# A change to a kernel

A Trainium2 kernel in raw Bass. Each change is traced through the code before it is run; then its result is given, and at the end why.

## The inputs

From the reference program:

~~~python
kernel_name = 'mk_adaln_d1_jaxref_r8_5b7c06'
~~~

The reference program's inputs, by name, type and shape:

~~~text
L0_attn_u: float32 [32, 256, 128]
L0_attn_pre_norm_w: float32 [128]
L0_attn_in_proj_w: float32 [384, 128]
L0_attn_short_w: float32 [384, 1, 3]
L0_attn_short_b: float32 [384]
L0_attn_log_poles: float32 [128, 16, 1]
L0_attn_residues: float32 [128, 16]
L0_attn_D_skip: float32 [128]
L0_attn_out_proj_w: float32 [128, 128]
L0_attn_post_norm_w: float32 [128]
L0_attn_l1_w: float32 [336, 128]
L0_attn_l2_w: float32 [336, 128]
L0_attn_l3_w: float32 [128, 336]
L0_ffn_gate_w: float32 [2, 128]
L0_ffn_w1: float32 [2, 128, 512]
L0_ffn_b1: float32 [2, 512]
L0_ffn_w2: float32 [2, 512, 128]
L0_ffn_b2: float32 [2, 128]
L0_ffn_sw1: float32 [128, 512]
L0_ffn_sb1: float32 [512]
L0_ffn_sw2: float32 [512, 128]
L0_ffn_sb2: float32 [128]
L0_c: float32 [32, 128]
L0_wmod: float32 [128, 768]
~~~

## The kernel

This version passes the check below. Parts that the changes do not touch are left out, as marked.

~~~python
from contextlib import ExitStack
import concourse.bass as bass
from concourse import mybir
F32 = mybir.dt.float32
F32R = mybir.dt.float32r
BF16 = mybir.dt.bfloat16
ALU = mybir.AluOpType
ACT = mybir.ActivationFunctionType
ds = bass.ds
P = 128
LN_EPS = 1e-5
RMS_EPS = 1e-6
TILES = 4
GT = TILES * P
def pack_columns(widths):
    at, out = 0, {}
    for name, w in widths:
        out[name] = (at, at + w)
        at += w
    return out, at
def setup_columns(batch, poles, length):
    return pack_columns([("cT", batch), ("residues", poles), ("log_poles", poles), ("d_skip", 1),
                         ("short_w", 9), ("short_b", 3), ("pre_w", 1), ("post_w", 1), ("gate", 2),
                         ("ident", P), ("time", length)])
def weight_columns(hidden):
    return pack_columns([("out", P), ("up_b", 3 * hidden // P)])
def split_columns(ff, hidden):
    return pack_columns([("l1", ff), ("l2", ff), ("up", 3 * hidden), ("gate", P)])
def adaln_block(nc, x, setup, wmod, win, weights, downs, raw, l3w, rows, out, batch, length, poles, ff, hidden):
    TOK = batch * length
    NG = TOK // GT
    NT = TOK // P
    SEQ = GT // length
    FFC = 3
    FW = ff // FFC
    HC = hidden // P
    UP = 3 * hidden // P
    CG = 8
    NCG = P // CG
    PARTS = 3
    REG = PARTS * CG * NT
    HW = 3 * P
    SLOTS = 5
    EARLY = SLOTS - 1
    HALF = CG // 2
    LAST = NCG - 1
# ... lines 47 to 51 left out
    MOD = 7
    RING = 4
    with ExitStack() as ctx:
        def sb(name, shape, dt=F32):
            return ctx.enter_context(nc.sbuf_tensor(name, shape, dt))
        def sem(name):
            return ctx.enter_context(nc.semaphore(name))
        bank = [ctx.enter_context(nc.psum_tensor(f"bank{i}", [P, 512], F32)) for i in range(8)]
        filt_dram = nc.dram_tensor("filter_parts", [P, PARTS * HW], BF16)
        mod_dram = nc.dram_tensor("modulation", [batch, 5 * P], F32)
# ... lines 62 to 80 left out
        with ExitStack() as early:
            def sb1(name, width, dt=F32):
                return early.enter_context(nc.sbuf_tensor(name, [P, width], dt))
            toep_early = sb1("toep_early", EARLY * 2 * half_w, BF16)
            with ExitStack() as phase1_only:
                def sb0(name, width, dt=F32):
                    return phase1_only.enter_context(nc.sbuf_tensor(name, [P, width], dt))
# ... lines 88 to 105 left out
        def C(name):
            return cst[:, sc[name][0]:sc[name][1]]
        def W(name):
            return w_sb[:, wc[name][0]:wc[name][1]]
        ident = C("ident")
        P1_LAG = 4
        wmod_at = TOK - raw_w - 6 * P
        filt_at = wmod_at - 3 * length - PARTS * HW // 2
        filt, filt_r, time = (x2T[:, filt_at + i * length:filt_at + (i + 1) * length] for i in range(3))
        filt_p = x2T[:, wmod_at - PARTS * HW // 2:wmod_at].bitcast(BF16)
        assert filt_at >= GT
        decay = [y_all[:, i * length:(i + 1) * length] for i in range(poles)]
        mod_at = poles * length
        mod_sb = y_all[0:batch, mod_at:mod_at + MOD * P]
        bias2 = y_all[0:batch, mod_at + MOD * P:mod_at + (MOD + 3) * P]
        sign = y_all[0:batch, mod_at + (MOD + 3) * P:mod_at + (MOD + 5) * P]
        taps_row = y_all[:, mod_at + (MOD + 5) * P:mod_at + (MOD + 11) * P]
        win_sb = y_all[:, mod_at + (MOD + 11) * P:mod_at + (MOD + 14) * P]
        raw_sb = x2T[:, TOK - raw_w:TOK]
        wmod_sb = x2T[:, TOK - raw_w - 6 * P:TOK - raw_w]
        names = """down_in setup_in time_in wmod_in win_in raw_in w_in x_in0 x_in1 x_in2 rows_in mod_out filt_out silu mod_mm mod_a mod_b mod_c mod_ready
        half_set decay_done filt_acc filt_zero filt_sum filt_d filt_1 filt_2 filt_3 filt_ready win_scaled w_hi_s w_lo_s gate_set
        mod1_in bn1 mvar1 veps1 rstd1_s cent_s h_s sumsq1_s meps1 rms1_s hnorm_s trh hT_s z_s zx2_s acc_s x2_s tap1 conv_s
        xvT_s trx xv1_s rest_s xv2_s rest_free
        conv_mm y_act y_dve
        yc_s trY yx_s up_mm up_act up_dve outp y2_s sumsq2 meps2 rms2 znorm_s trZ zT_hi zT_lo l3_mm xu_g xu_s ag_s xn_s
        gT_mm gT_s wd_hi wd_lo lo_dve lo_pool down_s ffoT_s trO g_now_s
        bn2 mvar2 veps2 rstd2_s cent2_s h2_s trH h2T_hi h2T_lo router x1_s x0_s fin
        xin_in mod3_in stored""".split()
        S = {n: sem(n) for n in names}
        toep_in = [sem(f"toep_in{i}") for i in range(2 * SLOTS)]
        passed = {str(e.engine): sem(f"passed{i}") for i, e in enumerate((nc.scalar, nc.vector, nc.gpsimd))}
        def toeplitz_half(i):
            t, at = (toep_early, i) if i < 2 * EARLY else (toep_late, i - 2 * EARLY)
            return t[:, at * half_w:(at + 1) * half_w]
        block = ctx.enter_context(nc.Block())
# ... lines 142 to 145 left out
        def hold(engine, name, value):
            engine.wait_ge(S[name], value)
            engine.sem_inc(passed[str(engine.engine)], 1)
        def tok(s, j):
            return res[:, ds(s * GT + j * P, P)]
        def group(s):
            return res[:, ds(s * GT, GT)]
        def by_channel(ap):
            return ap.rearrange("p (j g c) -> p g c j", j=TILES, c=CG)
        def packed(ap):
            return ap.rearrange("p (g c j) -> p g c j", j=TILES, c=CG)
        def xv_part(n, s):
            v = xv[:, :].rearrange("p (g q) -> p g q", q=REG)[:, :, n * CG * NT:(n + 1) * CG * NT]
            return v.rearrange("p g (c t) -> p g c t", t=NT)[:, :, :, ds(s * TILES, TILES)]
        def y_group(s):
            v = y_all.rearrange("p (g q) -> p g q", q=REG // 2)[:, :, 0:CG * NT]
            return v.rearrange("p g (c t) -> p g c t", t=NT)[:, :, :, ds(s * TILES, TILES)]
        def mod_rows(first, count, s):
            v = mod_dram.ap()[ds(s * SEQ, SEQ), first * P:(first + count) * P]
            return bass.AP(tensor=v.tensor, offset=v.offset, ap=[[0, P]] + [list(d) for d in v.ap])
        def mod_tile(t, row, rows, b):
            at = (b * rows + row) * P
            return t[:, at:at + P]
        def per_sequence(t, row, rows):
            v = t[:, :].rearrange("p (b r c) -> p b r c", b=SEQ, r=rows)[:, :, row:row + 1, :]
            return v.to_broadcast([P, SEQ, TILES // SEQ, P])
        def tiles(ap):
            return ap.rearrange("p (b q c) -> p b q c", b=SEQ, c=P)
        def phase1(engine, step, setup_part=None):
            for s in range(P1_LAG):
                step(s, s % 2)
                if setup_part:
                    setup_part(s)
            with engine.Fori(P1_LAG // 2, NG // 2) as h:
                step(h * 2, 0, True)
                step(h * 2 + 1, 1, True)
            for s in range(NG, NG + P1_LAG):
                step(s, s % 2)
        def split_by_dve(g):
            return isinstance(g, int) and g >= NG - 2
        def split_rest(engine, g):
            engine.wait_ge(S["rest_s"], g + 2)
            engine.tensor_copy(xv_part(1, g), packed(rest[:, :])).then_inc(S["xv2_s"], 1)
            engine.wait_ge(S["xv2_s"], g + 1)
            engine.tensor_tensor(xv_part(2, g), packed(rest[:, :]), xv_part(1, g), ALU.subtract).then_inc(S["rest_free"], 1)
        def z_bank(n, odd_step, lag):
            return bank[(1, 5)[(odd_step + lag) % 2] + n]
        def has(s, g_lag, loop):
            return loop or 0 <= s - g_lag < NG
        def phase3(engine, step):
            step(0, True, False)
            step(1, True, True)
            with engine.Fori(2, NG) as s:
                step(s, True, True, done=True)
            step(NG, False, True, done=True)
        CB = bank[3:8]
        Y_ACT, Y_DVE = (SLOTS + 1) // 2, SLOTS // 2
        def all_y(engine):
            engine.wait_ge(S["y_act"], NCG // SLOTS * Y_ACT + 2)
            engine.wait_ge(S["y_dve"], NCG // SLOTS * Y_DVE + 1)
        def copy_y(engine, s):
            engine.tensor_copy(by_channel(yc[:, :]), y_group(s)).then_inc(S["yc_s"], 1)
        BEFORE = 7
        MLP = 2 * FFC
        KS = UP + MLP
        UB = bank[4:8]
        L3B = (bank[0], bank[2])
        SQT = TILES // SEQ
        DVE_FULL = (1, 2, 3, 4, 5)
        LO_POOL = (9,)
        def ffn_place(k):
            return k if k < BEFORE else k + MLP
        FFN_PLACES = [ffn_place(k) for k in range(UP)]
        MLP_PLACES = [BEFORE + j for j in range(MLP)]
        ALL = sorted(FFN_PLACES + MLP_PLACES)
        BY_ACT = set(FFN_PLACES + MLP_PLACES[0::2])
        BY_DVE = set([ffn_place(k) for k in DVE_FULL] + MLP_PLACES[1::2])
        def places(s):
            if isinstance(s, int) and s == 0:
                return MLP_PLACES
            return FFN_PLACES if isinstance(s, int) and s == NG else ALL
        def count(kind, s, q):
            here = sum(1 for i in places(s) if i in kind and i <= q)
            if isinstance(s, int) and s == 0:
                return here
            return sum(1 for i in MLP_PLACES if i in kind) + (s - 1) * len(kind) + here
        def filled(s, q):
            return count(set(ALL), s, q)
        def same_bank_before(s, q):
            here = [i for i in places(s) if i < q and i % 4 == q % 4]
            if here:
                return s, here[-1]
            if isinstance(s, int) and s == 0:
                return None
            return s - 1, [i for i in places(s - 1) if i % 4 == q % 4][-1]
        def slot_used(s, k):
            return (s - 1) * UP + k - RING + 1
        LO_DVE = [k for k in range(UP) if k not in LO_POOL]
        def ring(t, k):
            return t[:, (k % RING) * GT:(k % RING + 1) * GT]
        def low_of_hidden(engine, s, k):
            engine.wait_ge(S["up_act"], count(BY_ACT, s, ffn_place(k)))
            engine.tensor_tensor(ring(hid_lo, k), ring(hid, k), ring(hid_hi, k).bitcast(F32),
                                 ALU.subtract).then_inc(S["lo_pool" if k in LO_POOL else "lo_dve"], 1)
        @block.sync
        def _(sp):
            def row_copies(dst, first, count, partitions):
                src = bass.AP(tensor=rows.tensor, offset=first * P, ap=[[0, partitions], [1, count * P]])
                sp.dma_start(dst, src).then_inc(S["rows_in"], 16)
            sp.dma_start(cst[:, :], setup[:, 0:setup_w - length]).then_inc(S["setup_in"], 16)
            sp.dma_start(wmod_sb, wmod).then_inc(S["wmod_in"], 16)
            sp.dma_start(time, setup[:, setup_w - length:]).then_inc(S["time_in"], 16)
            row_copies(bias2, 0, 3, batch)
            row_copies(taps_row, 3, 6, P)
            sp.dma_start(win_sb, win).then_inc(S["win_in"], 16)
            sp.dma_start(res3[:, 0:P1_LAG * TILES, :], x_tok[:, 0:P1_LAG * TILES, :]).then_inc(S["x_in0"], 16)
            sp.dma_start(raw_sb, raw).then_inc(S["raw_in"], 16)
            sp.wait_ge(S["mod_ready"], 1)
            sp.dma_start(mod_dram.ap(), mod_sb[:, 0:5 * P]).then_inc(S["mod_out"], 16)
            sp.wait_ge(S["mod_out"], 16)
            sp.dma_start(mod1[:, :], mod_rows(0, 2, 0)).then_inc(S["mod1_in"], 16)
            def load_x(first, end, done):
                tiles_of = slice(first * TILES, end * TILES)
                sp.dma_start(res3[:, tiles_of, :], x_tok[:, tiles_of, :]).then_inc(S[done], 16)
            def load_mod1(s):
                sp.wait_ge(S["h_s"], s)
                sp.dma_start(mod1[:, :], mod_rows(0, 2, s)).then_inc(S["mod1_in"], 16)
            load_x(P1_LAG, 2 * P1_LAG, "x_in1")
            load_mod1(1)
            load_x(2 * P1_LAG, NG, "x_in2")
            load_mod1(2)
            sp.dma_start(w_sb[:, :], weights).then_inc(S["w_in"], 16)
            sp.dma_start(l3_sb[:, :], l3w).then_inc(S["w_in"], 16)
            sp.wait_ge(S["filt_ready"], 1)
            sp.dma_start(filt_dram.ap(), filt_p).then_inc(S["filt_out"], 16)
            load_mod1(3)
            sp.wait_ge(S["filt_out"], 16)
            def load_toeplitz(cg, slot, half):
                src = filt_dram.ap()[ds(cg * CG + half * HALF, HALF), 0:1]
                rows = bass.AP(tensor=src.tensor, offset=src.offset, ap=[[1, P], [HW, HALF * PARTS], [1, 2 * P]])
                dst = toeplitz_half(2 * slot + half).rearrange("p (r k) -> p r k", k=2 * P)
                sp.dma_start(dst, rows).then_inc(toep_in[2 * slot + half], 16)
# ... lines 288 to 297 left out
            def refill(r, slot):
                for h in range(2):
                    sp.wait_ge(S["conv_mm"], ((r - 1) * SLOTS + slot) * 2 + h + 1)
                    load_toeplitz(r * SLOTS + slot, slot, h)
# ... lines 302 to 305 left out
            sp.wait_ge(S["conv_mm"], 2 * LAST)
            sp.dma_start(down_raw, downs).then_inc(S["down_in"], 16)
            sp.dma_start(xin3, x_tok[:, 0:TILES, :]).then_inc(S["xin_in"], 16)
            sp.dma_start(mod3[:, :], mod_rows(2, 3, 0)).then_inc(S["mod3_in"], 16)
            def load(s):
                sp.wait_ge(S["xn_s"], SEQ * (s + 1))
                sp.dma_start(xin3, x_tok[:, ds((s + 1) * TILES, TILES), :]).then_inc(S["xin_in"], 16)
                sp.wait_ge(S["h2_s"], s + 1)
                sp.dma_start(mod3[:, :], mod_rows(2, 3, s + 1)).then_inc(S["mod3_in"], 16)
            def store(g):
                sp.wait_ge(S["fin"], g + 1)
                sp.dma_start(out_tok[:, ds(g * TILES, TILES), :], res3[:, ds(g * TILES, TILES), :]).then_inc(S["stored"], 16)
# ... lines 318 to 326 left out
        def _(act):
            act.wait_ge(S["setup_in"], 16)
            act.activation(silu_c[:, :], C("cT"), ACT.Silu).then_inc(S["silu"], 1)
            act.wait_ge(S["time_in"], 16)
            for n in range(poles):
                lp = C("log_poles")[:, n:n + 1]
                act.activation(decay[n], time, ACT.Exp, scale=lp).then_inc(S["decay_done"], 1)
            act.wait_ge(S["raw_in"], 16)
            l12, ups = slice(0, 2 * ff), slice(2 * ff, raw_w)
            act.activation(w_hi[:, l12], raw_sb[:, l12], ACT.Copy, scale=C("post_w"))
# ... lines 337 to 339 left out
            def step(s, odd, loop=False):
                if has(s, 2, loop):
                    hold(act, "rms1_s", s - 1)
                    if has(s, 3, loop):
                        hold(act, "trh", s - 2)
                    for j in range(TILES):
                        i = act.activation(hnorm[:, j * P:(j + 1) * P], tok(s - 2, j), ACT.Copy, scale=rms[:, j:j + 1])
                    i.then_inc(S["hnorm_s"], 1)
                if has(s, 2, loop):
                    act.wait_ge(S["trh"], s - 1)
                    act.activation(hT[odd][:, :], bank[0][:, :], ACT.Copy).then_inc(S["hT_s"], 1)
                if has(s, 1, loop):
                    hold(act, "h_s", s)
                    for j in range(TILES):
                        i = act.activation(bank[7][:, j * P:(j + 1) * P], tok(s - 1, j), ACT.Square, accum_out=sumsq[:, j:j + 1])
                    i.then_inc(S["sumsq1_s"], 1)
                if has(s, 3, loop):
                    for n, (k, dst, scale) in enumerate(((1, acc1, C("short_w")[:, 5:6]), (2, accv, 1.0))):
                        hold(act, "z_s", (s - 3) * 2 + n + 1)
                        if has(s, 4, loop):
                            hold(act, "xvT_s", s - 3)
                        act.activation(dst[:, :], z_bank(n, odd, 3)[:, :], ACT.Identity, scale=scale,
                                       bias=C("short_b")[:, k:k + 1]).then_inc(S["acc_s"], 1)
                if has(s, 3, loop):
                    hold(act, "zx2_s", s - 2)
                    act.activation(x2T[:, ds((s - 3) * GT, GT)], bank[3][:, :], ACT.Identity,
                                   bias=C("short_b")[:, 0:1]).then_inc(S["x2_s"], 1)
                if has(s, 4, loop):
                    hold(act, "trx", s - 3)
                    act.activation(xv_part(0, s - 4), by_channel(bank[4][:, :]), ACT.Copy).then_inc(S["xv1_s"], 1)
            def setup_part(s):
                if s == P1_LAG - 1:
                    act.wait_ge(S["mod_out"], 16)
                    act.wait_ge(S["filt_out"], 16)
                    act.wait_ge(S["win_scaled"], 1)
                    act.wait_ge(S["w_lo_s"], 1)
            phase1(act, step, setup_part)
            def put(cg, b):
                hold(act, "conv_mm", 2 * (cg + 1))
                act.activation(y_all[:, ds(cg * (REG // 2), CG * NT)], CB[b][:, :], ACT.Copy).then_inc(S["y_act"], 1)
            act.activation(gelu_warm[:, :], gate_diff[:, :], ACT.Gelu_apprx_tanh)
            act.sem_inc(S["y_act"], 1)
            with act.Fori(0, NCG // SLOTS) as r:
                for b in range(0, SLOTS, 2):
                    put(r * SLOTS + b, b)
            put(LAST, 0)
            act.wait_ge(S["w_in"], 32)
            act.wait_ge(S["down_in"], 16)
            act.activation(w_down[0][:, :], down_raw, ACT.Copy).then_inc(S["wd_hi"], 1)
            def relu(s, k):
                q = ffn_place(k)
                bias = W("up_b")[:, k:k + 1]
                if k in DVE_FULL:
                    act.wait_ge(S["up_dve"], count(BY_DVE, s, q))
                    act.activation(ring(hid_hi, k), ring(hid, k), ACT.Copy).then_inc(S["up_act"], 1)
                    return
                act.wait_ge(S["up_mm"], filled(s, q))
                if not (isinstance(s, int) and slot_used(s, k) <= 0):
                    act.wait_ge(S["down_s"], slot_used(s, k))
                act.activation(ring(hid, k), UB[q % 4][:, :], ACT.Relu, bias=bias)
                act.activation(ring(hid_hi, k), UB[q % 4][:, :], ACT.Relu, bias=bias).then_inc(S["up_act"], 1)
# ... lines 401 to 439 left out
                    for b in range(SEQ):
                        of_b = slice(b * length, (b + 1) * length)
                        i = act.activation(ffoT[:, of_b], bank[3][:, of_b], ACT.Identity, scale=g_now[:, 2 * b + 1:2 * b + 2],
                                           bias=g_now[:, 2 * b:2 * b + 1])
                    i.then_inc(S["ffoT_s"], 1)
            phase3(act, step3)
        @block.vector
        def _(dve):
            dve.wait_ge(S["setup_in"], 16)
            dve.tensor_tensor(gate_diff[:, :], C("gate")[:, 1:2], C("gate")[:, 0:1], ALU.subtract).then_inc(S["gate_set"], 1)
            dve.wait_ge(S["mod_mm"], 1)
            m = bank[5][0:batch, :]
            m2 = bank[6][0:batch, 0:2 * P]
            def row(n, count=1):
                return mod_sb[:, n * P:(n + count) * P]
            dve.wait_ge(S["rows_in"], 32)
            dve.tensor_scalar(row(0), m[:, P:2 * P], 1.0, None, ALU.add)
            dve.tensor_copy(row(1), m[:, 0:P])
            dve.tensor_scalar(row(3), m2[:, 0:P], 1.0, None, ALU.add)
            dve.tensor_copy(row(4), m[:, 3 * P:4 * P])
            dve.tensor_scalar(sign[:, 0:P], m[:, 2 * P:3 * P], 0.0, 2.0, ALU.is_ge, ALU.mult)
            dve.tensor_scalar(sign[:, P:2 * P], m2[:, P:2 * P], 0.0, 2.0, ALU.is_ge, ALU.mult)
            dve.tensor_copy(row(2), m[:, 2 * P:3 * P])
            dve.tensor_copy(row(6), m2[:, P:2 * P])
            dve.tensor_tensor(bias2[:, 0:P], bias2[:, 0:P], bias2[:, P:2 * P], ALU.add).then_inc(S["mod_a"], 1)
            dve.wait_ge(S["mod_a"], 1)
            dve.tensor_tensor(bias2[:, 0:P], bias2[:, 0:P], bias2[:, 2 * P:3 * P], ALU.add)
            dve.tensor_scalar(sign, sign, -1.0, None, ALU.add)
            for n in (2, 6):
                i = dve.scalar_tensor_tensor(row(n), row(n), -1.0, row(n), ALU.mult, ALU.max)
            i.then_inc(S["mod_b"], 1)
            dve.wait_ge(S["mod_b"], 1)
            for n, at_s in ((2, 0), (6, P)):
                i = dve.scalar_tensor_tensor(row(n), row(n), 0.25, sign[:, at_s:at_s + P], ALU.max, ALU.mult)
            i.then_inc(S["mod_c"], 1)
            dve.wait_ge(S["mod_c"], 1)
            dve.tensor_tensor(row(5), row(6), bias2[:, 0:P], ALU.mult).then_inc(S["mod_ready"], 1)
            acc = (filt, filt_r)
            for n in range(poles):
                dve.wait_ge(S["decay_done"], n + 1)
                r = C("residues")[:, n:n + 1]
                if n < 2:
                    dve.tensor_scalar(acc[n], decay[n], r, None, ALU.mult).then_inc(S["filt_acc"], 1)
                else:
                    dve.wait_ge(S["filt_acc"], n - 1)
                    dve.scalar_tensor_tensor(acc[n % 2], decay[n], r, acc[n % 2], ALU.mult, ALU.add).then_inc(S["filt_acc"], 1)
            dve.wait_ge(S["filt_acc"], poles)
            dve.tensor_tensor(filt, filt, filt_r, ALU.add).then_inc(S["filt_sum"], 1)
            dve.wait_ge(S["filt_sum"], 1)
            dve.tensor_tensor(filt[:, 0:1], filt[:, 0:1], C("d_skip"), ALU.add).then_inc(S["filt_d"], 1)
            def scale_win():
                dve.wait_ge(S["win_in"], 16)
                dve.wait_ge(S["rows_in"], 32)
                dve.tensor_scalar(win_x1[:, :], win_sb[:, P:2 * P], C("pre_w"), None, ALU.mult)
                for k in range(3):
                    for n, at_w in enumerate((0, 2 * P)):
                        at = (3 * n + k) * P
                        i = dve.scalar_tensor_tensor(win_taps[:, at:at + P], win_sb[:, at_w:at_w + P], C("pre_w"), taps_row[:, at:at + P],
                                                     ALU.mult, ALU.mult)
                i.then_inc(S["win_scaled"], 1)
                dve.wait_ge(S["gT_mm"], 1)
                for k in range(2):
                    i = dve.tensor_copy(gT[:, :].rearrange("p (b k) -> p k b", k=2)[:, k, :], bank[4][:, k * batch:(k + 1) * batch])
                i.then_inc(S["gT_s"], 1)
            def split_filter():
                taps = [filt_p[:, n * HW + P - 1:n * HW + P - 1 + length] for n in range(PARTS)]
                dve.wait_ge(S["filt_zero"], 1)
                dve.wait_ge(S["filt_d"], 1)
                dve.tensor_copy(taps[0], filt).then_inc(S["filt_1"], 1)
                dve.wait_ge(S["filt_1"], 1)
                dve.tensor_tensor(filt_r, filt, taps[0], ALU.subtract).then_inc(S["filt_2"], 1)
                dve.wait_ge(S["filt_2"], 1)
                dve.tensor_copy(taps[1], filt_r).then_inc(S["filt_3"], 1)
                dve.wait_ge(S["filt_3"], 1)
                dve.tensor_tensor(taps[2], filt_r, taps[1], ALU.subtract).then_inc(S["filt_ready"], 1)
            high = w_hi[:, :].bitcast(F32)
            def split_weights():
                dve.wait_ge(S["w_hi_s"], 1)
                dve.scalar_tensor_tensor(w_lo[:, 0:2 * ff], raw_sb[:, 0:2 * ff], C("post_w"), high[:, 0:2 * ff], ALU.mult, ALU.subtract)
                dve.scalar_tensor_tensor(w_lo[:, raw_w:], high[:, raw_w:], -1.0, gate_diff[:, :].to_broadcast([P, P]), ALU.mult, ALU.add)
                dve.tensor_tensor(w_lo[:, 2 * ff:raw_w], raw_sb[:, 2 * ff:], high[:, 2 * ff:raw_w], ALU.subtract).then_inc(S["w_lo_s"], 1)
            def normalise(s, dst, cent, rows, scale_row, shift_row, tag, rstd_tag, meanwhile=None):
                for j in range(TILES):
                    i = dve.scalar_tensor_tensor(cent(j), tok(s, j), mv[:, 2 * j:2 * j + 1],
                                                 mod_tile(rows, scale_row[0], scale_row[1], j * P // length),
                                                 ALU.subtract, ALU.mult)
                i.then_inc(S[tag], 1)
                if meanwhile:
                    meanwhile()
                dve.wait_ge(S[tag], s + 1)
                dve.wait_ge(S[rstd_tag], s + 1)
                for j in range(TILES):
                    i = dve.scalar_tensor_tensor(dst(j), cent(j), rstd[:, j:j + 1],
                                                 mod_tile(rows, shift_row[0], shift_row[1], j * P // length),
                                                 ALU.mult, ALU.add)
                return i
            def statistics(s, bn, mvar):
                for j in range(TILES):
                    i = dve.bn_stats(stats[:, 6 * j:6 * j + 6], tok(s, j))
                i.then_inc(S[bn], 1)
                aggregate(s, bn, mvar)
            def aggregate(s, bn, mvar):
                hold(dve, bn, s + 1)
                for j in range(TILES):
                    i = dve.bn_aggr(mv[:, 2 * j:2 * j + 2], stats[:, 6 * j:6 * j + 6])
                i.then_inc(S[mvar], 1)
                dve.wait_ge(S[mvar], s + 1)
            def step(s, odd, loop=False):
                if has(s, 0, loop):
                    dve.wait_ge(S["x_in0"], 16)
                    if loop:
                        dve.wait_ge(S["x_in1"], 16)
                        dve.wait_ge(S["x_in2"], 16)
                    statistics(s, "bn1", "mvar1")
                if has(s, 3, loop):
                    def tap(lag):
                        v = acc1[:, :].rearrange("p (b t) -> p b t", t=length)[:, :, lag:length]
                        z = z_bank(0, odd, 3)[:, :].rearrange("p (b t) -> p b t", t=length)[:, :, 0:length - lag]
                        return dve.scalar_tensor_tensor(v, z, C("short_w")[:, 5 - lag:6 - lag], v, ALU.mult, ALU.add)
                    dve.wait_ge(S["acc_s"], (s - 3) * 2 + 1)
                    tap(1).then_inc(S["tap1"], 1)
                    dve.wait_ge(S["tap1"], s - 2)
                    tap(2).then_inc(S["conv_s"], 1)
                if has(s, 4, loop):
                    dve.wait_ge(S["xv1_s"], s - 3)
                    dve.wait_ge(S["rest_free"], s - 3)
                    dve.tensor_tensor(packed(rest[:, :]), by_channel(bank[4][:, :]), xv_part(0, s - 4),
                                      ALU.subtract).then_inc(S["rest_s"], 1)
                    if split_by_dve(s - 4):
                        split_rest(dve, s - 4)
                if has(s, 0, loop):
                    dve.wait_ge(S["mod1_in"], (s + 1) * 16)
                    normalise(s, lambda j: tok(s, j), lambda j: tok(s, j), mod1, (0, 2), (1, 2), "cent_s", "rstd1_s").then_inc(S["h_s"], 1)
            dve.sem_inc(S["rest_s"], 1)
            def setup_part(s):
                if s < 3:
                    (scale_win, split_filter, split_weights)[s]()
            phase1(dve, step, setup_part)
            def put(cg, b):
                dve.wait_ge(S["conv_mm"], 2 * (cg + 1))
                dve.tensor_copy(y_all[:, ds(cg * (REG // 2), CG * NT)], CB[b][:, :]).then_inc(S["y_dve"], 1)
            dve.sem_inc(S["y_dve"], 1)
            with dve.Fori(0, NCG // SLOTS) as r:
                for b in range(1, SLOTS, 2):
                    put(r * SLOTS + b, b)
            all_y(dve)
            copy_y(dve, 0)
            def relu(s, k):
                q = ffn_place(k)
                dve.wait_ge(S["up_mm"], filled(s, q))
                if not (isinstance(s, int) and slot_used(s, k) <= 0):
                    dve.wait_ge(S["down_s"], slot_used(s, k))
                dve.tensor_scalar(ring(hid, k), UB[q % 4][:, :], W("up_b")[:, k:k + 1], 0.0, ALU.add, ALU.max).then_inc(S["up_dve"], 1)
            def low_part(parts, src, done):
                dve.tensor_tensor(parts[1][:, :], src, parts[0][:, :].bitcast(F32), ALU.subtract).then_inc(S[done], 1)
            def finish(g):
                dve.wait_ge(S["trO"], g + 1)
                dve.tensor_tensor(group(g), group(g), bank[0][:, :], ALU.add).then_inc(S["fin"], 1)
            def step3(s, mixer, ffn, done=False):
                if mixer:
                    dve.wait_ge(S["trY"], s + 1)
                    dve.tensor_tensor(yx[:, :], bank[0][:, :], x2T[:, ds(s * GT, GT)], ALU.mult).then_inc(S["yx_s"], 1)
                if ffn:
                    dve.wait_ge(S["router"], s)
                    for h in range(2):
                        i = dve.scalar_tensor_tensor(h2T1[h][:, :], bank[1][:, :], 0.0, h2T[h][:, :].bitcast(F32), ALU.is_gt, ALU.mult)
                    i.then_inc(S["x1_s"], 1)
                if mixer:
                    dve.wait_ge(S["outp"], s + 1)
                    dve.tensor_tensor(y2[:, :], bank[2][:, :], group(s), ALU.add).then_inc(S["y2_s"], 1)
                if isinstance(s, int) and s == 0:
                    dve.wait_ge(S["wd_hi"], 1)
# ... lines 612 to 627 left out
                if mixer:
                    for n in range(FFC):
# ... lines 630 to 632 left out
                        m = mlp[:, n * GT:(n + 1) * GT]
                        dve.tensor_tensor(m, UB[q % 4][0:FW, :], m, ALU.mult).then_inc(S["up_dve"], 1)
                if ffn:
                    low_of_hidden(dve, s, 7)
                if mixer:
                    dve.wait_ge(S["xu_s"], s + 1)
                    def add_mlp(b):
                        dve.wait_ge(S["ag_s"], SEQ * s + b + 1)
                        dve.tensor_tensor(res[:, ds(s * GT + b * length, length)], y2[:, b * length:(b + 1) * length],
                                          xin[:, b * length:(b + 1) * length], ALU.add).then_inc(S["xn_s"], 1)
                    for b in range(SEQ):
                        dve.wait_ge(S["l3_mm"], SEQ * s + b + 1)
                        dve.tensor_tensor(tiles(y2[:, :])[:, b], tiles(L3B[b][:, :])[:, b], per_sequence(mod3, 0, 3)[:, b],
                                          ALU.mult).then_inc(S["ag_s"], 1)
                        add_mlp(b)
                        hold(dve, "xn_s", SEQ * s + b + 1)
# ... lines 649 to 652 left out
                    normalise(s, lambda j: hn2[:, j * P:(j + 1) * P], lambda j: cent2[:, j * P:(j + 1) * P], mod3, (1, 3), (2, 3),
                              "cent2_s", "rstd2_s", (lambda: low_of_hidden(dve, s, 8)) if ffn else None).then_inc(S["h2_s"], 1)
                elif ffn:
                    low_of_hidden(dve, s, 8)
                if ffn:
                    for k in (10, 11):
                        low_of_hidden(dve, s, k)
                if mixer:
                    dve.wait_ge(S["h2T_hi"], s + 1)
                    low_part(h2T, bank[1][:, :], "h2T_lo")
            phase3(dve, step3)
            finish(NG - 1)
        @block.gpsimd
        def _(pool):
            pool.sem_inc(S["rest_free"], 1)
            pool.memset(filt_p, 0.0).then_inc(S["filt_zero"], 1)
            pool.memset(half[:, :], -0.5).then_inc(S["half_set"], 1)
            pool.wait_ge(S["half_set"], 1)
            pool.wait_ge(S["mod_out"], 16)
            def inverse_root(dst, src, mul, eps, mid, done, n):
                pool.tensor_scalar(dst, src, mul, eps, ALU.mult, ALU.add).then_inc(S[mid], 1)
                pool.wait_ge(S[mid], n)
                pool.tensor_tensor(dst, dst, half[:, :], ALU.pow).then_inc(S[done], 1)
            var = mv[:, :].rearrange("p (j k) -> p j k", k=2)[:, :, 1]
            def rms_scale(s, loop):
                hold(pool, "sumsq1_s", s)
                if has(s, 2, loop):
                    hold(pool, "hnorm_s", s - 1)
                inverse_root(rms[:, :], sumsq[:, :], 1.0 / P, RMS_EPS, "meps1", "rms1_s", s)
            def step(s, odd, loop=False):
                if isinstance(s, int) and 0 < s < P1_LAG:
                    rms_scale(s, loop)
                if has(s, 0, loop):
                    hold(pool, "mvar1", s + 1)
                    if has(s, 1, loop):
                        hold(pool, "h_s", s)
                    inverse_root(rstd[:, :], var, 1.0, LN_EPS, "veps1", "rstd1_s", s + 1)
                if has(s, 1, loop) and not (isinstance(s, int) and s < P1_LAG):
                    rms_scale(s, loop)
                if has(s, 3, loop):
                    pool.wait_ge(S["conv_s"], s - 2)
                    pool.wait_ge(S["acc_s"], (s - 2) * 2)
                    if has(s, 4, loop):
                        pool.wait_ge(S["trx"], s - 3)
                    a, v, dst = (t[:, :].rearrange("p (j t) -> p j t", t=P) for t in (acc1, accv, xvT))
                    pool.tensor_tensor(dst[:, :, ::-1], a, v, ALU.mult).then_inc(S["xvT_s"], 1)
                if has(s, 4, loop) and not split_by_dve(s - 4):
                    split_rest(pool, s - 4)
            phase1(pool, step)
            def step3(s, mixer, ffn, done=False, last=False):
# ... lines 703 to 713 left out
                if mixer:
                    pool.wait_ge(S["mod3_in"], (s + 1) * 16)
                    pool.wait_ge(S["xin_in"], (s + 1) * 16)
                    pool.tensor_tensor(tiles(cent2[:, :]), tiles(y2[:, :]), per_sequence(mod3, 0, 3), ALU.mult).then_inc(S["xu_g"], 1)
                    pool.wait_ge(S["xu_g"], s + 1)
                    pool.tensor_tensor(xin[:, :], xin[:, :], cent2[:, :], ALU.add).then_inc(S["xu_s"], 1)
                    if not last:
                        if isinstance(s, int) and s == 0:
                            all_y(pool)
                        pool.wait_ge(S["trY"], s + 1)
# ... lines 724 to 730 left out
            step3(1, True, True)
            with pool.Fori(2, NG - 1) as s:
                step3(s, True, True, done=True)
            step3(NG - 1, True, True, done=True, last=True)
            step3(NG, False, True, done=True)
        @block.tensor
        def _(pe):
            pe.wait_ge(S["silu"], 1)
            pe.wait_ge(S["wmod_in"], 16)
            pe.matmul(bank[5][0:batch, :], silu_c[:, :], wmod_sb[:, 0:512], start=True, stop=True)
            pe.matmul(bank[6][0:batch, 0:256], silu_c[:, :], wmod_sb[:, 512:768], start=True, stop=True).then_inc(S["mod_mm"], 1)
            pe.wait_ge(S["mod_ready"], 1)
            for k, row in enumerate((5, 6)):
                i = pe.transpose(bank[4][:, k * batch:(k + 1) * batch], mod_sb[:, row * P:(row + 1) * P], ident[0:batch, 0:batch])
            i.then_inc(S["gT_mm"], 1)
            pe.wait_ge(S["win_scaled"], 1)
            pe.wait_ge(S["gT_s"], 1)
            def transposes(dst, src):
                for j in range(TILES):
                    i = pe.transpose(dst[:, j * P:(j + 1) * P], src[:, j * P:(j + 1) * P], ident)
                return i
            def by_sequence(ap):
                return ap.rearrange("p (b t) -> p b t", t=length)
            def with_taps(dst, h, first):
                for lag in range(3):
                    at = (first + 2 - lag) * P
                    i = pe.matmul(by_sequence(dst[:, :])[:, :, lag:], win_taps[:, at:at + P],
                                  by_sequence(h[:, :])[:, :, 0:length - lag], start=lag == 0, stop=lag == 2,
                                  skip_group_check=True)
                return i
            def step(s, odd, loop=False):
                if has(s, 2, loop):
                    pe.wait_ge(S["hnorm_s"], s - 1)
                    if has(s, 3, loop):
                        pe.wait_ge(S["hT_s"], s - 2)
                    transposes(bank[0], hnorm).then_inc(S["trh"], 1)
                if has(s, 4, loop):
                    pe.wait_ge(S["xvT_s"], s - 3)
                    pe.wait_ge(S["rest_s"], s - 3)
                    transposes(bank[4], xvT).then_inc(S["trx"], 1)
                if has(s, 3, loop):
                    if has(s, 4, loop):
                        pe.wait_ge(S["x2_s"], s - 3)
                    with_taps(bank[3], hT[1 - odd], 0).then_inc(S["zx2_s"], 1)
                if has(s, 2, loop):
                    pe.wait_ge(S["hT_s"], s - 1)
                    if has(s, 4, loop):
                        pe.wait_ge(S["conv_s"], s - 3)
                    pe.matmul(z_bank(0, odd, 2)[:, :], win_x1[:, :], hT[odd][:, :], start=True, stop=True).then_inc(S["z_s"], 1)
                    if has(s, 4, loop):
                        pe.wait_ge(S["acc_s"], (s - 3) * 2)
                    with_taps(z_bank(1, odd, 2), hT[odd], 3).then_inc(S["z_s"], 1)
# ... lines 783 to 785 left out
            def convolve(r, slot):
# ... lines 787 to 791 left out
                for c in range(CG):
                    if c % HALF == 0:
                        pe.wait_ge(toep_in[2 * slot + c // HALF], (r + 1) * 16)
                    T = toeplitz_half(2 * slot + c // HALF)
# ... lines 796 to 813 left out
            pe.wait_ge(S["w_lo_s"], 1)
            pe.wait_ge(S["w_in"], 32)
            def bank_free(s, q):
                before = same_bank_before(s, q)
                if before is None:
                    return
                if before[1] in BY_DVE:
                    pe.wait_ge(S["up_dve"], count(BY_DVE, *before))
                else:
                    pe.wait_ge(S["up_act"], count(BY_ACT, *before))
            def split_matmul(dst, column, width, src):
                for w, x, first, last in ((w_hi, src[0], True, False), (w_hi, src[1], False, False), (w_lo, src[0], False, True)):
                    i = pe.matmul(dst, w[:, column:column + width], x[:, :], start=first, stop=last)
                return i
            def up(s, first, end=None):
                for k in range(first, end or first + 1):
                    q = ffn_place(k)
                    bank_free(s, q)
                    split_matmul(UB[q % 4][:, :], fc["up"][0] + k * P, P, (h2T, h2T1, h2T0)[k // HC]).then_inc(S["up_mm"], 1)
            def down(s, k):
                if k in LO_POOL:
                    pe.wait_ge(S["lo_pool"], (s - 1) * len(LO_POOL) + LO_POOL.index(k) + 1)
                else:
                    pe.wait_ge(S["lo_dve"], (s - 1) * len(LO_DVE) + LO_DVE.index(k) + 1)
                hi, lo = (w[:, k * P:(k + 1) * P] for w in w_down)
                for w, x, n in ((hi, hid_hi, 0), (hi, hid_lo, 1), (lo, hid_hi, 2)):
                    i = pe.matmul(bank[3][:, :], w, ring(x, k), start=k == 0 and n == 0, stop=k == UP - 1 and n == 2)
                i.then_inc(S["down_s"], 1)
            def transpose_output(g):
                pe.wait_ge(S["ffoT_s"], g + 1)
                transposes(bank[0], ffoT).then_inc(S["trO"], 1)
# ... lines 845 to 911 left out
def kernel(**inputs):
# ... lines 913 to 918 left out
    poles, ff, hidden = a["attn_residues"].shape[1], a["attn_l1_w"].shape[0], a["ffn_sw1"].shape[1]
    f = np.float32
    def chunks(w, rows):
        return w.reshape(-1, rows, w.shape[-1]).transpose(1, 0, 2).reshape(rows, -1)
# ... lines 923 to 941 left out
    aps = {k: nc.dram_tensor(k, v.shape, mybir.dt.from_np(v.dtype), kind="ExternalInput").ap() for k, v in arrays.items()}
    out = nc.dram_tensor("out", (batch * length, d), F32, kind="ExternalOutput").ap()
# ... lines 944 to 948 left out
~~~

## The check

Each version is built for the chip and then run in the instruction-level simulator with its race detector on. The run must end, and the outputs must be finite and agree with the reference within bounds. A version can fail by a data race, a semaphore race, a deadlock, NaN or inf, wrong values, a read of memory that it has not written, or a refusal by the build. The simulator fills memory that was never written with NaN and refuses most reads of bytes that still belong to an earlier tile.

## Change 1, to the kernel above

~~~diff
--- before.py
+++ after.py
@@ -123,7 +123,7 @@
         win_sb = y_all[:, mod_at + (MOD + 11) * P:mod_at + (MOD + 14) * P]
         raw_sb = x2T[:, TOK - raw_w:TOK]
         wmod_sb = x2T[:, TOK - raw_w - 6 * P:TOK - raw_w]
-        names = """down_in setup_in time_in wmod_in win_in raw_in w_in x_in0 x_in1 x_in2 rows_in mod_out filt_out silu mod_mm mod_a mod_b mod_c mod_ready
+        names = """down_in setup_in time_in wmod_in win_in raw_in w_in x_in0 x_in1 x_in2 rows_in mod_out filt_out silu mod_mm mod01_ready mod01_out mod_a mod_b mod_c mod_ready
         half_set decay_done filt_acc filt_zero filt_sum filt_d filt_1 filt_2 filt_3 filt_ready win_scaled w_hi_s w_lo_s gate_set
         mod1_in bn1 mvar1 veps1 rstd1_s cent_s h_s sumsq1_s meps1 rms1_s hnorm_s trh hT_s z_s zx2_s acc_s x2_s tap1 conv_s
         xvT_s trx xv1_s rest_s xv2_s rest_free
@@ -260,10 +260,12 @@
             sp.dma_start(win_sb, win).then_inc(S["win_in"], 16)
             sp.dma_start(res3[:, 0:P1_LAG * TILES, :], x_tok[:, 0:P1_LAG * TILES, :]).then_inc(S["x_in0"], 16)
             sp.dma_start(raw_sb, raw).then_inc(S["raw_in"], 16)
+            sp.wait_ge(S["mod01_ready"], 1)
+            sp.dma_start(mod_dram.ap()[:, 0:2 * P], mod_sb[:, 0:2 * P]).then_inc(S["mod01_out"], 16)
+            sp.wait_ge(S["mod01_out"], 16)
+            sp.dma_start(mod1[:, :], mod_rows(0, 2, 0)).then_inc(S["mod1_in"], 16)
             sp.wait_ge(S["mod_ready"], 1)
-            sp.dma_start(mod_dram.ap(), mod_sb[:, 0:5 * P]).then_inc(S["mod_out"], 16)
-            sp.wait_ge(S["mod_out"], 16)
-            sp.dma_start(mod1[:, :], mod_rows(0, 2, 0)).then_inc(S["mod1_in"], 16)
+            sp.dma_start(mod_dram.ap()[:, 2 * P:], mod_sb[:, 2 * P:5 * P]).then_inc(S["mod_out"], 16)
             def load_x(first, end, done):
                 tiles_of = slice(first * TILES, end * TILES)
                 sp.dma_start(res3[:, tiles_of, :], x_tok[:, tiles_of, :]).then_inc(S[done], 16)
@@ -369,6 +371,7 @@
                     act.activation(xv_part(0, s - 4), by_channel(bank[4][:, :]), ACT.Copy).then_inc(S["xv1_s"], 1)
             def setup_part(s):
                 if s == P1_LAG - 1:
+                    act.wait_ge(S["mod01_out"], 16)
                     act.wait_ge(S["mod_out"], 16)
                     act.wait_ge(S["filt_out"], 16)
                     act.wait_ge(S["win_scaled"], 1)
@@ -452,9 +455,9 @@
             m2 = bank[6][0:batch, 0:2 * P]
             def row(n, count=1):
                 return mod_sb[:, n * P:(n + count) * P]
+            dve.tensor_scalar(row(0), m[:, P:2 * P], 1.0, None, ALU.add)
+            dve.tensor_copy(row(1), m[:, 0:P]).then_inc(S["mod01_ready"], 1)
             dve.wait_ge(S["rows_in"], 32)
-            dve.tensor_scalar(row(0), m[:, P:2 * P], 1.0, None, ALU.add)
-            dve.tensor_copy(row(1), m[:, 0:P])
             dve.tensor_scalar(row(3), m2[:, 0:P], 1.0, None, ALU.add)
             dve.tensor_copy(row(4), m[:, 3 * P:4 * P])
             dve.tensor_scalar(sign[:, 0:P], m[:, 2 * P:3 * P], 0.0, 2.0, ALU.is_ge, ALU.mult)
@@ -475,18 +478,20 @@
             dve.wait_ge(S["mod_c"], 1)
             dve.tensor_tensor(row(5), row(6), bias2[:, 0:P], ALU.mult).then_inc(S["mod_ready"], 1)
             acc = (filt, filt_r)
-            for n in range(poles):
-                dve.wait_ge(S["decay_done"], n + 1)
-                r = C("residues")[:, n:n + 1]
-                if n < 2:
-                    dve.tensor_scalar(acc[n], decay[n], r, None, ALU.mult).then_inc(S["filt_acc"], 1)
-                else:
-                    dve.wait_ge(S["filt_acc"], n - 1)
-                    dve.scalar_tensor_tensor(acc[n % 2], decay[n], r, acc[n % 2], ALU.mult, ALU.add).then_inc(S["filt_acc"], 1)
-            dve.wait_ge(S["filt_acc"], poles)
-            dve.tensor_tensor(filt, filt, filt_r, ALU.add).then_inc(S["filt_sum"], 1)
-            dve.wait_ge(S["filt_sum"], 1)
-            dve.tensor_tensor(filt[:, 0:1], filt[:, 0:1], C("d_skip"), ALU.add).then_inc(S["filt_d"], 1)
+            def sum_poles(first, end):
+                for n in range(first, end):
+                    dve.wait_ge(S["decay_done"], n + 1)
+                    r = C("residues")[:, n:n + 1]
+                    if n < 2:
+                        dve.tensor_scalar(acc[n], decay[n], r, None, ALU.mult).then_inc(S["filt_acc"], 1)
+                    else:
+                        dve.wait_ge(S["filt_acc"], n - 1)
+                        dve.scalar_tensor_tensor(acc[n % 2], decay[n], r, acc[n % 2], ALU.mult, ALU.add).then_inc(S["filt_acc"], 1)
+                if end == poles:
+                    dve.wait_ge(S["filt_acc"], poles)
+                    dve.tensor_tensor(filt, filt, filt_r, ALU.add).then_inc(S["filt_sum"], 1)
+                    dve.wait_ge(S["filt_sum"], 1)
+                    dve.tensor_tensor(filt[:, 0:1], filt[:, 0:1], C("d_skip"), ALU.add).then_inc(S["filt_d"], 1)
             def scale_win():
                 dve.wait_ge(S["win_in"], 16)
                 dve.wait_ge(S["rows_in"], 32)
@@ -545,7 +550,7 @@
                 i.then_inc(S[mvar], 1)
                 dve.wait_ge(S[mvar], s + 1)
             def step(s, odd, loop=False):
-                if has(s, 0, loop):
+                if has(s, 0, loop) and not (isinstance(s, int) and s == 0):
                     dve.wait_ge(S["x_in0"], 16)
                     if loop:
                         dve.wait_ge(S["x_in1"], 16)
@@ -570,6 +575,19 @@
                 if has(s, 0, loop):
                     dve.wait_ge(S["mod1_in"], (s + 1) * 16)
                     normalise(s, lambda j: tok(s, j), lambda j: tok(s, j), mod1, (0, 2), (1, 2), "cent_s", "rstd1_s").then_inc(S["h_s"], 1)
+            dve.sem_inc(S["rest_s"], 1)
+            EARLY_POLES = 6
+            def setup_part(s):
+                if s == 0:
+                    sum_poles(0, EARLY_POLES)
+                elif s == 1:
+                    sum_poles(EARLY_POLES, poles)
+                elif s == 2:
+                    split_filter()
+                    split_weights()
+            dve.wait_ge(S["x_in0"], 16)
+            statistics(0, "bn1", "mvar1")
+            scale_win()
             dve.sem_inc(S["rest_s"], 1)
             def setup_part(s):
                 if s < 3:
@@ -668,7 +686,6 @@
             pool.memset(filt_p, 0.0).then_inc(S["filt_zero"], 1)
             pool.memset(half[:, :], -0.5).then_inc(S["half_set"], 1)
             pool.wait_ge(S["half_set"], 1)
-            pool.wait_ge(S["mod_out"], 16)
             def inverse_root(dst, src, mul, eps, mid, done, n):
                 pool.tensor_scalar(dst, src, mul, eps, ALU.mult, ALU.add).then_inc(S[mid], 1)
                 pool.wait_ge(S[mid], n)
~~~

### Trace

1. Hunks in order.
- Names: adds semaphores `mod01_ready` and `mod01_out`.
- Sync queue: `mod_sb[:, 0:2 * P]` is stored first to `mod_dram` columns 0 to 255, then `mod1` is loaded. The store of columns 256 to 639 follows under `mod_out`, and the queue's own wait on `mod_out` is gone.
- Scalar `setup_part`: adds a wait on `mod01_out`.
- Vector setup: rows 0 and 1 are produced before the wait on `rows_in`, with an increment of `mod01_ready`.
- Vector filter: the loop over poles becomes the body of `sum_poles(first, end)`.
- Vector `step`: statistics are skipped for integer s = 0.
- Vector before `phase1`: adds a `rest_s` increment, `EARLY_POLES`, a new `setup_part`, `statistics(0, ...)` and `scale_win()`. The old increment and the old `def setup_part` follow as context.
- Pool: removes its wait on `mod_out`.

2. Do the early rows have their inputs? `dve.wait_ge(S["mod_mm"], 1)` stands before them, and that increment is on the second of two matmuls. The Trainium skill says matmuls complete in program order, so bank 5 is complete. Row 0 reads `m[:, P:2 * P]` and row 1 reads `m[:, 0:P]`. Neither reads `bias2` or `taps_row`, so `rows_in` is not needed. Each is one PSUM input to an SBUF output, legal on the Vector engine.

3. Is row 0 complete when row 1 increments `mod01_ready`? The Trainium skill describes the Vector queue as strict FIFO but warns that its drain is no data-visibility fence for a dependent instruction behind it. Here the two writes are disjoint and the reader waits on the later instruction. The skill states no separate completion-order rule for this exact pair, so it remains a small uncertainty rather than a finding.

4. Are the DRAM transfers ordered? The first store fills columns 0 to 255; `sp.wait_ge(S["mod01_out"], 16)` follows; `mod_rows(0, 2, 0)` reads exactly those columns. The second store covers `2 * P` to `5 * P`, 384 columns on both sides. Its range is disjoint from all `mod1` loads. The later `mod3` load reads columns 256 to 639 without a direct sync wait on `mod_out`. The scalar engine still waits for `mod_out` before its later `xv1_s` work. Part of the route to `conv_mm` lies in the partly omitted `convolve`, so this point is not needed for the verdict.

5. Does the sync queue block the first step? After `mod01_ready`, it loads `mod1`, waits for `mod_ready`, issues the remaining store and x loads, then waits for `h_s` 1. `mod_ready` is incremented by row 5's multiply on Vector before any of the moved statistics. That order has no cycle.

6. Which `setup_part` reaches `phase1(dve, step, setup_part)`? The added definition calls `sum_poles(0, EARLY_POLES)` and `sum_poles(EARLY_POLES, poles)`. After `scale_win()`, the unchanged context still reads:
`dve.sem_inc(S["rest_s"], 1)`
`def setup_part(s):`
`if s < 3:`
and the surviving body line is `(scale_win, split_filter, split_weights)[s]()`. Python binds the name again, so the last definition is passed. The added one is dead. The only printed calls of `sum_poles` are in the dead definition.

7. Vector by hand. Before `phase1`: `statistics(0)` gives `bn1` = 1 and `mvar1` = 1. `scale_win()` gives `win_scaled` = 1, waits for `gT_mm` 1, then gives `gT_s` = 1. PE supplies `gT_mm` after `mod_ready`, before its own wait on `win_scaled`, so there is no cycle. `rest_s` receives 1 twice and stands at 2.

8. First trips. `step(0, 0)` skips statistics, then normalises once `mod1_in` is 16 and `rstd1_s` is 1; `h_s` becomes 1. The old `setup_part(0)` runs `scale_win` again, so `win_scaled` and `gT_s` become 2. `step(1, 1)` takes statistics for s = 1, waits for `mod1_in` 32, which sync supplies after `h_s` 1, and leaves `h_s` at 2. Then `setup_part(1)` runs `split_filter`.

9. Can `split_filter` proceed? It executes `dve.wait_ge(S["filt_zero"], 1)`, met by the Pool memset, then `dve.wait_ge(S["filt_d"], 1)`. The increment of `filt_d` is the last line inside `sum_poles`, under `if end == poles`. That function is never called. The value stays 0, and Vector waits for ever. No later Vector instruction can repair this.

10. Do other queues stop too? Sync waits on `filt_ready`, whose only printed increment is at the end of `split_filter`. The scalar engine at s = 3 waits on `filt_out`, which sync cannot issue. Pool at s = 3 waits for `conv_s` 1, which Vector increments only in step 3. The run cannot end.

11. Does the doubled `rest_s` show up first? Pool's `split_rest` for g = 0 waits for `rest_s` 2, now met before `rest` is written. That is a fault, but Pool enters it at s = 4, behind the `conv_s` wait that never clears. It is unreachable here. The Pool's removed `mod_out` wait likewise causes no earlier failure in the printed steps.

12. Does the second `scale_win` race before the hang? It rewrites `win_x1` and `win_taps` after `h_s` 1. PE waited only for `win_scaled` 1 and `gT_s` 1, both met by the first call. PE step 2 reads `win_x1` after `hT_s` 1. The chain is `h_s` 1, scalar squares, Pool `rms1_s` 1, scalar `hnorm_s` 1, PE `trh`, scalar `hT_s` 1. None of those waits follows the second `scale_win`. So the rewrite and the PE read lack an ordering edge, and PE can reach that read even though Vector later hangs. In time, the rewrite starts at once after `h_s`, while the read follows several scalar, Pool and PE stages. The two carry identical values. This is a real rival outcome, met first if the detector judges by ordering edges.

13. Weighing. The never-incremented `filt_d` stops Vector on every schedule at setup part 1. The unordered second `scale_win` is a possible earlier report, and the doubled `rest_s` lies behind the hang. The forecast is a deadlock, with a data race as the main alternative.

Verdict before the run: it deadlocks (chance of passing: 2 in 100).

### Result

The version failed with a data race.

~~~text
RaceCondition: Single-core race (core 0)
READ(win_x1) without proper synchronization with prior op WRITE(win_x1) which is DVE instruction #43, but this READ is only synchronized with DVE instructions through #42.
Prior Instruction I-1033 : DVE TensorScalarPtr wait:S[rows_in]>=32 out=[dt.float32@win_x1_set:[[128, 128], [1, 128]]] in=[dt.float32@xv_set+6528:[[12288, 128], [1, 128]], dt.float32@cst_set+77:[[209, 128], [1, 1]]] op0=AluOpType.mult reverse0=False op1=AluOpType.bypass reverse1=False apply_transpose=False is_tensor_scalar_addr=False is_scalar_tensor_tensor=False is_tensor_tensor_scan=False negate_second_output=False 
Current Instruction I-2067 :  PE Matmult wait:S[hT_s]>=1 out=[dt.float32@bank1_set:[[512, 128], [1, 512]]] in=[dt.float32@hT0_set:[[512, 128], [1, 512]], dt.float32@win_x1_set:[[128, 128], [1, 128]]] start_tensor_calc=True stop_tensor_calc=True tile_size=(128, 128) tile_position=(0, 0)  update:S[z_s]++1
~~~

## Trying a fix

Steps 6 and 12 found this: the surviving old `setup_part` reruns `scale_win`, so Vector write #43 of `win_x1` (I-1033) is unordered with Tensor read I-2067 behind `hT_s` 1. The leftover binding and its second `rest_s` increment (steps 9, 11) must both go.

~~~diff
--- before.py
+++ after.py
@@ -589,8 +589,4 @@
             statistics(0, "bn1", "mvar1")
             scale_win()
-            dve.sem_inc(S["rest_s"], 1)
-            def setup_part(s):
-                if s < 3:
-                    (scale_win, split_filter, split_weights)[s]()
             phase1(dve, step, setup_part)
             def put(cg, b):
~~~

`scale_win` then runs once, before `phase1`, so `win_scaled` 1 and `gT_s` 1 cover its only writes. The new `setup_part` sums the poles, raises `filt_d` and then splits the filter, and `rest_s` starts at 1. The risk is a fault hidden so far: the `mod3` load relies on a partly omitted chain for `mod_out`, and Pool no longer waits on it. The scalar wait ahead of every `xv` write makes that unlikely. Chance of passing: 88 in 100.

The patched version passed the check.

The pass confirms that the leftover binding and second `rest_s` increment can go; neither was tested alone, nor the patched version run on a chip. It cures the fault and gives up nothing. One reason in the forecast is too wide: "ahead of every `xv` write" holds for `xv_part`, but the message places `win_sb`, a slice of `y_all`, in `xv_set`, so setup writes through `y_all` come before that wait.

## Why change 1 failed

The deciding rule, which the message applies here, is that a read and a write of the same bytes on two engines need an ordering edge one way or the other. A count already met by the first `scale_win()` gives no edge to a later call. Before the change `scale_win` ran once, and PE's `win_scaled` wait covered it.

The second write carries the same values, so the race alone probably leaves numbers intact. By the code, `filt_d` stays at 0, so a chip would hang in `split_filter` (not run).

The trace in hindsight. Step 13 went wrong. Step 12 had the exact pair, but step 13 called it "a possible earlier report" and put the hang first. Step 12's own chain showed that PE's read does not depend on `filt_d`, so the hang cannot hold it back, and that no wait covers the second write; an order-based detector stops there.

Step 10 misplaces the stops. With Vector stuck after `step(1, 1)`, `h_s` stays at 2. Scalar stops at `hold(act, "h_s", s)` for s = 3, before its `filt_out` wait. Pool stops at `hold(pool, "mvar1", s + 1)` for s = 2, before `conv_s`. Step 11's conclusion that Pool never reaches `split_rest` stands, but for that earlier reason. Step 5 has a slip that changes nothing: only the `x_in1` load comes before the wait for `h_s` 1, and the `x_in2` load follows it.

The hang and the doubled `rest_s`, both named in the trace, are absent from the patched version: the added `setup_part` calls `sum_poles`, and one increment is left before `phase1`.

To carry over. When a change moves a setup call earlier but a later definition of the same name survives, check what runs twice and whether each reader is ordered after, or before, every write of its bytes, the repeated ones included. Rank an unordered pair that is reached before a hang ahead of that hang, even if timing or equal values make it look harmless.
